# A change to a kernel

A Trainium2 kernel in raw Bass. Each change is traced through the code before it is run; then its result is given, and at the end why.

## The inputs

From the reference program:

~~~python
kernel_name = 'mk_vit_tower_d1_tok_img1024_r4_007efb'
~~~

The reference program's inputs, by name, type and shape:

~~~text
x: float32 [64, 3, 96, 96]
L0_tok_W: float32 [256, 768]
L0_tok_b: float32 [256]
L0_attn_g1: float32 [256]
L0_attn_b1: float32 [256]
L0_attn_Wa: float32 [256, 256]
L0_attn_ba: float32 [256]
L0_attn_Wb: float32 [256, 256]
L0_attn_bb: float32 [256]
L0_attn_Wc: float32 [256, 256]
L0_attn_bc: float32 [256]
L0_attn_g2: float32 [256]
L0_attn_b2: float32 [256]
L0_attn_W1: float32 [256, 1024]
L0_attn_bm1: float32 [1024]
L0_attn_W2: float32 [1024, 256]
L0_attn_bm2: float32 [256]
L0_ffn_w_q: float32 [256, 2048]
L0_ffn_bn_gamma: float32 [2048]
L0_ffn_bn_beta: float32 [2048]
L0_ffn_keys: float32 [8, 64, 2, 128]
L0_ffn_down_embed: float32 [4096, 256]
L0_ffn_up_embed: float32 [4096, 256]
~~~

## The kernel

This version passes the check below. Parts that the changes do not touch are left out, as marked.

~~~python
from contextlib import ExitStack
import numpy as np
import concourse.bass as bass
from concourse import mybir
ALU = mybir.AluOpType
ACT = mybir.ActivationFunctionType
AX_X = mybir.AxisListType.X
F32 = mybir.dt.float32
F16 = mybir.dt.float16
BF16 = mybir.dt.bfloat16
U32 = mybir.dt.uint32
U16 = mybir.dt.uint16
P = 128
IMAGES, SEQ, DIM, PATCH = 64, 36, 256, 768
TOKENS = IMAGES * SEQ
TILES = TOKENS // P
HALVES = 2
BT = 3
BLK = BT * P
BPH = TILES // HALVES // BT
HT = BT * BPH
DC = DIM // P
KC = PATCH // P
HID = 1024
HC = HID // P
HEADS, NKEYS, TOPK = 8, 64, 8
PH = 2 * HEADS
QC = PH * P
PICKS = HEADS * TOPK
EA, EB = 128, 32
GB = 2
GT = GB * P
NBLK = TOKENS // GT
FOLD_AT, SIM_AT, TURN_FIRST, GATE, LAST_SIM = 7, 14, 5, 8, 14
PRE, MID = 10, 13
SHIFT, GROUP = 4, 4
GROUPS = EB // GROUP
RING, RING_MORE = 6, 2
AHEAD = 8
BQ = EB // 2
PAIRS = P // 2
UNIT = 16
X_SCALE = 2.0 ** 11
W_SCALE = 2.0 ** 15
EPS = 1e-5
EXPONENT = 0x7F800000
STEPS = [("Y", 0), ("Y", 1), ("Y", 2), ("tG", 0), ("tG", 1), ("G", 0), ("G", 1), ("tG", 2), ("C", 0), ("G", 2),
         ("tM", 0), ("Ma", 0), ("C", 1), ("Mb", 0), ("C", 2), ("tM", 1), ("Ma", 1), ("tM", 2), ("Mb", 1), ("tF", 0),
         ("T", 0), ("Ma", 2), ("S", 0), ("Mb", 2), ("R", 0), ("tF", 1), ("R", 1), ("tF", 2), ("R", 2)]
INSIDE = {("tG", 0): ("Y", 2, 1), ("C", 1): ("Ma", 0, 4), ("C", 2): ("Mb", 0, 1), ("tM", 1): ("Mb", 0, 2)}
ROW_STEPS = [("Y", 0), ("Y", 1), ("Y", 2), ("G", 0), ("C", 0), ("G", 1), ("G", 2), ("C", 1), ("C", 2),
             ("M", 0), ("M", 1), ("M", 2)]
def numbered(*kinds):
    order = [s for s in STEPS if s[0] in kinds]
    return {s: n for n, s in enumerate(order)}, len(order)
ROW_USE, ROW_USES = numbered("Y", "Mb", "S")
COL_USE, COL_USES = numbered("tG", "tM", "tF", "C")
COLS_USE, COLS_USES = numbered("tG", "tM")
FREE_USE, FREES = numbered("tF", "C")
PART_PRODUCTS = [(w, x, c) for c in range(DC) for w, x in ((0, 0), (0, 1), (1, 0))]
COL_PRODUCTS = [(x, v, c) for x, v in ((0, 0), (0, 1), (1, 0)) for c in range(DC)]
OUT_USE = {}
_n = 0
for _s in STEPS:
    if _s[0] in ("G", "Ma"):
        OUT_USE[_s] = _n
        _n += 3 * DC if _s[0] == "G" else HC
OUT_USES = _n
OB = 3
assert OUT_USES % OB == 0
def vit_tower_kernel(nc, t):
    ctx = ExitStack()
    with ctx:
        def sem(name):
            return ctx.enter_context(nc.semaphore(name))
        def sb(name, shape, dt=F32):
            return ctx.enter_context(nc.sbuf_tensor(name, shape, dt))
        ps = ctx.enter_context(nc.psum_tensor("ps", [P, 8, 512], F32))
        ident = sb("ident", [P, P])
        row_exp = sb("row_exp", [P, PICKS])
        neg_half = sb("neg_half", [P, PH])
        ARENA, FIRST_END, TABLE = 37888, 37376, EB * DC * EA
        arena = sb("arena", [P, FIRST_END + SHIFT * DC * EA + TABLE])
        table_in = arena[:, FIRST_END:FIRST_END + TABLE].rearrange("p (b n) -> p b n", b=EB)
        down_parts = arena[:, FIRST_END + SHIFT * DC * EA:].bitcast(F16) \
            .rearrange("p (b h n) -> p b h n", b=EB, h=2)
        at = [0]
        def carve(*shape, dt=F32):
            n = int(np.prod(shape)) // (1 if dt == F32 else 2)
            v = arena[:, at[0]:at[0] + n]
            at[0] += n
# ... lines 92 to 209 left out
        score = sb("score", [P, HEADS, TOPK])
        pick = sb("pick", [P, HEADS, TOPK], U16)
        places = sb("places", [P, 2, PICKS, 2], U16)
        exps_in = sb("exps_in", [P, PICKS])
        exps = sb("exps", [P, PICKS])
        norm_z = sb("norm_z", [P, HEADS])
        inv_z = sb("inv_z", [P, HEADS])
        keys_xy = sb("keys_xy", [P, 2, PICKS], F16)
        upper = sb("upper", [P, PICKS], F16)
        picks = sb("picks", [P, 2, 3, 2, PICKS])
# ... lines 220 to 227 left out
        def small(*shape):
            n = int(np.prod(shape))
            v = spare_words[:, small_at[0]:small_at[0] + n]
            small_at[0] += n
            assert small_at[0] <= RING_MORE * 512
            return v.rearrange("p (a b) -> p a b", a=shape[0]) if len(shape) == 2 else v
# ... lines 234 to 248 left out
        def ring_slot(i, r, ch):
            return ring[((2 * i + r) * 8 + ch) % RING].rearrange("p (b t) -> p b t", t=16)
        up_store = nc.dram_tensor("up_parts_dram", (P, EB, 2, DIM), F16, kind="Internal").ap()
        def row_slot(j):
            return ps[:, j // 2, (j % 2) * DIM:(j % 2) * DIM + DIM]
        def back_slot(j):
            return ps[:, 2 + j // 2, (j % 2) * DIM:(j % 2) * DIM + DIM]
        def col_slot(c):
            return ps[:, 2 + c, 0:BLK]
        def out_slot(n):
            return ps[:, 4 + n % OB, 0:BLK]
        def weight_slot(m):
            return row_slot(3)[:, 0:P] if m else out_slot(0)[:, 0:P]
# ... lines 262 to 325 left out
        s_sims = sem("sims_in_sbuf")
        s_simsf = sem("sims_in_sbuf_free")
        s_b6 = sem("turn_bank_free")
        s_ones = sem("selector_ready")
        s_d = sem("down_ready")
        s_a = sem("acts_ready")
        s_ex = sem("scores_ready")
        s_em = sem("exponents_ready")
        s_e = sem("exps_ready")
        s_pk = sem("picks_ready")
        s_v = sem("picks_turned")
        s_tv = sem("turned_in_sbuf")
        s_vf = sem("turned_free")
        s_oh = sem("onehots_ready")
        s_g = sem("spread_ready")
        s_gf = sem("spread_multiplied")
        s_hi = sem("product_first_parts_ready")
        s_lo = sem("product_parts_ready")
        s_o = sem("expert_out_ready")
# ... lines 345 to 348 left out
        def _(sp):
# ... lines 350 to 358 left out
            for k in range(BPH):
                sp.wait_ge(s_row, BT * (ROW_USE["Y", k] + 1))
                if k == 0:
                    for j in range(BT):
                        sp.dma_start(patches[:, k, j], t["patches"][BPH, :, j]).then_inc(s_first_patch[j], 16)
                else:
                    sp.dma_start(patches[:, k], t["patches"][BPH + k]).then_inc(s_patch[k], 16)
            def store_rows(hf, k):
                sp.wait_ge(s_xn, hf * BPH + k + 1)
                sp.dma_start(t["resid"][:, (hf * BPH + k) * BT:(hf * BPH + k + 1) * BT, :], embed[:, k]) \
                    .then_inc(s_sp1[k], 16)
                sp.wait_ge(s_colf, hf * FREES + FREE_USE["tF", k] + 2)
                sp.dma_start(t["feat"][:, :, (hf * BPH + k) * BLK:(hf * BPH + k + 1) * BLK], feat[:, k]) \
                    .then_inc(s_sp2[k], 16)
# ... lines 373 to 391 left out
            for k in range(BPH):
                sp.wait_ge(s_sp2[k], 16 * (HALVES + 1))
                sp.wait_ge(s_sp1[k], 16 * (HALVES + 1))
            for r in range(2):
                sp.dma_start(res_row[r], t["resid"][:, r, :]).then_inc(s_res[r], 16)
            def block2(i, par, last):
                for r in range(2):
                    T = 2 * i + r
                    sp.wait_ge(s_of, T + 3)
                    sp.dma_start(t["out"][:, bass.ds(T, 1) if not isinstance(T, int) else slice(T, T + 1), :],
                                 res_row[r].unsqueeze(1)).then_inc(s_st[r], 16)
                    if not last:
                        sp.wait_ge(s_st[r], 16 * i + 16)
                        sp.dma_start(res_row[r].unsqueeze(1),
                                     t["resid"][:, bass.ds(T + 2, 1) if not isinstance(T, int) else slice(T + 2, T + 3), :]) \
                            .then_inc(s_res[r], 16)
            def load2(i, par):
                sp.wait_ge(s_sim, 2 * GB * (i - 1))
                off = i * GT
                sp.dma_start(feat2[:, par], t["feat"][:, :, bass.ds(off, GT) if not isinstance(i, int) else slice(off, off + GT)]) \
                    .then_inc(s_f2[par], 16)
            for i in range(2):
# ... lines 414 to 425 left out
        def _(pool):
            chain = [0]
            def link(ins):
                chain[0] += 1
                ins.then_inc(s_pool, 1)
                pool.wait_ge(s_pool, chain[0])
            link(pool.memset(ident[:, :], 0.0))
            pool.affine_select(out=ident[:, :], in_=ident[:, :], compare_op=ALU.not_equal, fill=1.0,
                               base=0, pattern=[[-1, P]], channel_multiplier=1).then_inc(s_const, 1)
            pool.memset(exps[:, :], 1.0)
            pool.memset(row_exp[:, :], float(np.exp(1.0))).then_inc(s_const, 1)
            pool.memset(neg_half[:, :], -0.5).then_inc(s_const, 1)
            pool.iota(iota8[:, :], pattern=[[1, TOPK]], base=0, channel_multiplier=0,
                      allow_small_or_imprecise_dtypes=True).then_inc(s_const, 1)
            pool.iota(iota_row[:, :], pattern=[[1, EA]], base=0, channel_multiplier=0,
                      allow_small_or_imprecise_dtypes=True).then_inc(s_const, 1)
            pool.wait_ge(s_const, 5)
            def rstd_step(n):
                pool.wait_ge(s_var, n)
                pool.tensor_tensor(rstd[:, :], var_eps[:, :], neg_half[:, 0:BT], ALU.pow).then_inc(s_rstd, 1)
            for hf in range(HALVES):
                nv = [0]
                per_v = 4 * BPH
                def rstd_next():
                    nv[0] += 1
                    rstd_step(hf * per_v + nv[0])
                def centre(k):
                    pool.wait_ge(s_xn, hf * BPH + k + 1)
                    if k == 0:
                        pool.wait_ge(s_rowf, (hf * ROW_USES + ROW_USE["S", 0] + 2) * BT)
                    pool.tensor_tensor(centred[:, k], normed[:, k],
                                       shift.unsqueeze(1).to_broadcast([P, BT, DIM]), ALU.subtract) \
                        .then_inc(s_cen, 1)
                def base(k):
                    pool.wait_ge(s_h2, hf * BPH + BPH)
                    a = resid[:, k]
                    pool.tensor_tensor(a, a, embed[:, k], ALU.add).then_inc(s_pool, 1)
                    pool.wait_ge(s_pool, hf * BPH + k + 1 + chain[0])
                    pool.tensor_tensor(a, a, mlp_bias.unsqueeze(1).to_broadcast([P, BT, DIM]), ALU.add) \
                        .then_inc(s_base, 1)
                for kind, k in ROW_STEPS:
# ... lines 467 to 482 left out
                assert nv[0] == per_v
            for p0, p1, v in ((0, P, 0.0), (0, 1, 1.0), (32, 33, 1.0), (64, 65, 1.0)):
                pool.memset(part_ones[p0:p1, :], v).then_inc(s_ones, 1)
                pool.wait_ge(s_ones, {0: 1, 32: 3, 64: 4}[p0] + (p1 == 1))
            pool.wait_ge(s_fhi, 1)
            pool.tensor_tensor(feat_first[:, 1, :], feat2[:, 0].rearrange("p c n -> p (c n)"),
                               feat_first[:, 0, :], ALU.subtract).then_inc(s_fsplit, 1)
            pool.wait_ge(s_b, 4)
            pool.tensor_tensor(q_scale[:, :], q_vare[:, :], neg_half[:, :], ALU.pow).then_inc(s_bpool, 1)
            def exps_step(T):
                pool.wait_ge(s_ex, T + 1)
                later = score[:, :, 1:TOPK]
                e_in = exps_in[:, :].rearrange("p (h k) -> p h k", h=HEADS)[:, :, 1:TOPK]
                pool.tensor_tensor(e_in, later, score[:, :, 0:1].to_broadcast([P, HEADS, TOPK - 1]),
                                   ALU.subtract).then_inc(s_em, 1)
                pool.wait_ge(s_em, T + 1)
                pool.tensor_tensor(exps[:, :].rearrange("p (h k) -> p h k", h=HEADS)[:, :, 1:TOPK],
                                   row_exp[:, 0:HEADS * (TOPK - 1)].rearrange("p (h k) -> p h k", h=HEADS), e_in,
                                   ALU.pow).then_inc(s_e, 1)
            def split_features(i, parts, par):
                pool.wait_ge(s_fhi, i + 1)
                pool.tensor_tensor(parts[:, 1, :], feat2[:, par].rearrange("p c n -> p (c n)"),
                                   parts[:, 0, :], ALU.subtract).then_inc(s_fsplit, 1)
            def product_rests(i, par, r):
                for ch in range(8):
                    pool.wait_ge(s_hi, (2 * i + r) * 8 + ch + 1)
                    at = r * P + ch % 2 * PAIRS + ch // 2 * UNIT
                    pool.tensor_tensor(act_parts[:, par, :, at:at + 16, 1],
                                       ring_slot(i, r, ch),
                                       act_parts[:, par, :, at:at + 16, 0], ALU.subtract).then_inc(s_lo, 1)
            def block_rests(i, par):
                product_rests(i, par, 0)
                exps_step(2 * i + 2)
                product_rests(i, par, 1)
                if i + 2 < NBLK:
                    split_features(i + 2, feat_parts[par], par)
                exps_step(2 * i + 3)
            split_features(1, feat_parts[1], 1)
            exps_step(0)
            exps_step(1)
            for i in range(NBLK - 1):
                block_rests(i, i % 2)
            product_rests(NBLK - 1, 0, 0)
            product_rests(NBLK - 1, 0, 1)
        @block.scalar
        def _(act):
            act.dma_start(col_par[:, :, :], t["col_par"]).then_inc(s_colpar, 16)
            loads = [("tok_b", tok_bias), ("pos", pos_row), ("mlp_b2", mlp_bias)]
            for name, dst in loads:
                act.dma_start(dst, t[name].to_broadcast([P, DIM])).then_inc(s_bp, 16)
            for name, dst in [("gate_b", gate_bias[:, :, :]),
                              ("mlp_b1", hid_bias[:, :]), ("bn_par", bn_par[:, :, :])]:
# ... lines 535 to 537 left out
            def scale_weights(m, c):
                act.wait_ge(s_wscale, m + 1)
                nc.scalar.activation(raw_w[m][:, c, :], raw_w[m][:, c, :], ACT.Identity,
                                     scale=w_sc[:, m, c:c + 1]).then_inc(s_wwide, 1)
            def first_weights(m, c):
                act.wait_ge(s_wwide, 2 * m + c + 1)
                nc.scalar.activation(part_w[m][:, 0, c, :], raw_w[m][:, c, :], ACT.Copy).then_inc(s_whi, 1)
# ... lines 545 to 548 left out
            for k in range(BPH):
                act.sem_inc(s_sp2[k], 16)
            for hf in range(HALVES):
                for kind, k in STEPS:
                    if kind in ("tG", "tM"):
                        g, n = (0, COLS_USE[kind, k]) if kind == "tG" else (2, COLS_USE[kind, k])
                        act.wait_ge(s_col, hf * COL_USES + COL_USE[kind, k] + 1)
                        if hf * COLS_USES + n:
# ... lines 557 to 564 left out
                    elif kind == "G":
                        if k != 1:
                            act.wait_ge(s_state, hf * BPH + (1 if k == 0 else 2))
                        for n in range(3 * DC):
                            g, e = n // DC, n % DC
# ... lines 570 to 601 left out
            def copy_turned(T):
                act.wait_ge(s_v, T + 1)
                for m in range(2):
                    p0 = m * PAIRS
                    nc.scalar.activation(
                        turned[p0:p0 + PAIRS, :, :, :],
                        ps[p0:p0 + PAIRS, 6, 0:3 * P].rearrange("p (c n) -> p c n", c=3)[:, :, p0:p0 + PAIRS]
                        .unsqueeze(3).to_broadcast([PAIRS, 3, PAIRS, 2]),
                        ACT.Copy).then_inc(s_tv, 1)
                    nc.scalar.activation(turned_w[p0:p0 + PAIRS, :],
                                         ps[p0:p0 + PAIRS, 6, 2 * P + p0:2 * P + p0 + PAIRS],
                                         ACT.Copy).then_inc(s_b6, 1)
            def copy_sims(T, used, first=0, end=2):
                for n in range(first, end):
                    act.wait_ge(s_sim, 2 * T + n + 1)
                    if used and n == 0:
                        act.wait_ge(s_simsf, T - 1)
                    nc.scalar.activation(sims2[T % 2][:, n * 512:(n + 1) * 512], ps[:, 6, :], ACT.Copy) \
                        .then_inc(s_sims, 1)
            def split_features(parts, par, loads):
                act.wait_ge(s_f2[par], loads)
                nc.scalar.activation(parts[:, 0, :], feat2[:, par].rearrange("p c n -> p (c n)"),
                                     ACT.Copy).then_inc(s_fhi, 1)
            def gelus(i, par, first, end):
                for q in range(first, end):
                    act.wait_ge(s_d, 16 * i + q + 1)
                    nc.scalar.activation(acts[:, par, 2 * q:2 * q + 2, :],
                                         ps[:, q % 2, :].rearrange("p (b n) -> p b n", b=2),
                                         ACT.Gelu_apprx_tanh, scale=act_scale[:, 0:1]).then_inc(s_a, 1)
            def product_parts(i, par, r, first, end):
                for ch in range(first, end):
                    act.wait_ge(s_gf, (2 * i + r) * 8 + ch + 1 + 4)
                    at = r * P + ch % 2 * PAIRS + ch // 2 * UNIT
                    nc.scalar.activation(act_parts[:, par, :, at:at + 16, 0],
                                         ring_slot(i, r, ch),
                                         ACT.Copy).then_inc(s_hi, 1)
            act.wait_ge(s_cen, HALVES * BPH)
            act.wait_ge(s_scale, HALVES)
            split_features(feat_first, 0, 16)
            split_features(feat_parts[1], 1, 16)
# ... lines 642 to 645 left out
            for k in range(BPH):
                act.wait_ge(s_sp1[k], 16 * (HALVES + 1))
                act.wait_ge(s_sp2[k], 16 * (HALVES + 1))
            copy_sims(0, False)
            gelus(0, 0, FOLD_AT, SIM_AT)
# ... lines 651 to 656 left out
            def block_of_two(i, par):
                other = 1 - par
                more = i + 1 < NBLK
                product_parts(i, par, 0, 0, 4)
                copy_turned(2 * i + 1)
                product_parts(i, par, 0, 4, 8)
                if i == 0:
                    gelus(1, 1, PRE, MID)
                if more:
                    copy_sims(2 * i + 3, True)
                product_parts(i, par, 1, 0, 4)
                if i and more:
                    gelus(i + 1, other, 0, 1)
                for q, (first, end) in enumerate(((4, 6), (6, 7), (7, 8))):
                    product_parts(i, par, 1, first, end)
                    if i and more:
                        gelus(i + 1, other, q + 1, q + 2)
                if i + 2 < NBLK:
                    split_features(feat_parts[par], par, 16 * (i // 2 + 2))
                if i and more:
                    gelus(i + 1, other, 4, GATE)
                if more:
                    copy_turned(2 * i + 2)
                    gelus(i + 1, other, GATE if i else MID, LAST_SIM)
                if i + 2 < NBLK:
                    copy_sims(2 * i + 4, True, 0, 1)
                if more:
                    gelus(i + 1, other, LAST_SIM, BQ)
                if i + 2 < NBLK:
                    copy_sims(2 * i + 4, True, 1, 2)
# ... lines 687 to 689 left out
        def _(pe):
# ... lines 691 to 698 left out
            for hf in range(HALVES):
                def cols_free(step):
                    order = [x for x in STEPS if x in COL_USE]
                    before = order[order.index(step) - 1]
                    if before in COLS_USE:
                        pe.wait_ge(s_colsb, hf * COLS_USES + COLS_USE[before] + 1)
                    elif step == order[0]:
                        pe.wait_ge(s_colf, hf * FREES + 1)
                    else:
                        pe.wait_ge(s_colf, hf * FREES + FREE_USE[before] + 2)
                def turn(src, kind, k, ready):
                    pe.wait_ge(ready, hf * BPH + k + 1)
                    cols_free((kind, k))
                    for c in range(DC):
                        for j in range(BT):
                            ins = nc.tensor.transpose(col_slot(c)[:, j * P:(j + 1) * P],
                                                      src[:, k, j, c * P:(c + 1) * P], ident[:, :])
                    ins.then_inc(s_col, 1)
                def turn_weight_max(m):
                    pe.wait_ge(s_wmax, m + 1)
                    nc.tensor.matmul(weight_slot(m), w_row_max[:, m:m + 1].to_broadcast([P, P]),
                                     ident[:, :], start=True, stop=True).then_inc(s_wall, 1)
                def rows_free(kind, k, j):
                    pe.wait_ge(s_rowf, (hf * ROW_USES + ROW_USE[kind, k]) * BT + max(j + 1, 2))
                def turn_back(k):
                    pe.wait_ge(s_state, hf * BPH + k + 2)
                    cols_free(("C", k))
                    for j in range(BT):
                        for c in range(DC):
                            ins = nc.tensor.transpose(back_slot(j)[:, c * P:(c + 1) * P],
                                                      state[:, k, c, j * P:(j + 1) * P], ident[:, :])
                    ins.then_inc(s_col, 1)
                def inside(*place):
                    for (kind, k), where in INSIDE.items():
                        if where == place:
                            if kind == "C":
                                turn_back(k)
                            else:
                                turn(normed, kind, k, s_hn if kind == "tG" else s_h2)
                for kind, k in STEPS:
# ... lines 739 to 762 left out
                    elif kind in ("G", "Ma"):
                        pe.wait_ge(s_wlo, 2 if kind == "G" else 4)
                        n_c = COLS_USE["t" + kind[0], k]
                        pe.wait_ge(s_colhi, hf * COLS_USES + n_c + 1)
# ... lines 767 to 813 left out
            def down_piece(i, parts, q, first, end):
                if first == 0:
                    pe.wait_ge(s_a, 16 * i + q + 1)
                for k in range(first, end):
                    b, n = divmod(k, len(PART_PRODUCTS))
                    w, x, c = PART_PRODUCTS[n]
                    ins = nc.tensor.matmul(ps[:, q % 2, b * GT:(b + 1) * GT],
                                           down_parts[:, 2 * q + b, w, c * EA:(c + 1) * EA],
                                           parts[:, x, c * GT:(c + 1) * GT],
                                           start=(n == 0), stop=(n == len(PART_PRODUCTS) - 1))
                if end == 2 * len(PART_PRODUCTS):
                    ins.then_inc(s_d, 1)
            def down(i, parts, first, end):
                for q in range(first, end):
                    down_piece(i, parts, q, 0, 2 * len(PART_PRODUCTS))
            pe.sem_inc(s_a, 2)
            pe.wait_ge(s_rowf, (HALVES * ROW_USES + 1) * BT)
            pe.wait_ge(s_b, 2)
            for c in range(DC):
                ins = nc.tensor.matmul(back_slot(0)[:, c * P:(c + 1) * P], delta[:, c:c + 1].to_broadcast([P, P]),
                                       ident[:, :], start=True, stop=True)
            ins.then_inc(s_bpe, 1)
            pe.wait_ge(s_split, HALVES * GROUPS)
            pe.wait_ge(s_fsplit, 1)
            down(0, feat_first, 0, 2)
# ... lines 839 to 868 left out
            def bank6_free(turns, sim_halves):
                if turns:
                    pe.wait_ge(s_b6, 2 * turns)
                if sim_halves:
                    pe.wait_ge(s_sims, sim_halves)
            def sim_bias_parts(n, first):
                return nc.tensor.matmul(ps[:, 6, :], part_ones[:, :], bias_parts[:, n * 512:(n + 1) * 512],
                                        start=first, stop=not first)
            def sim(i, par, r, n, bias_first=True):
                turns = 2 * i - 1 + r if i else 0
                if r == 0 and n == 0 and i:
                    pe.wait_ge(s_fsplit, i + 1)
# ... lines 881 to 885 left out
                                           w_sim[:, c, n * 512:(n + 1) * 512],
                                           start=(c == 0 and not bias_first),
                                           stop=(c == DC - 1 and bias_first))
                if not bias_first:
                    pe.wait_ge(s_bias, 2)
                    pe.wait_ge(s_ones, 4)
                    ins = sim_bias_parts(n, False)
                ins.then_inc(s_sim, 1)
            def turn_picks(i, r, sim_halves):
                pe.wait_ge(s_pk, 2 * i + r + 1)
                pe.wait_ge(s_vf, 2 * i + r + 1)
                bank6_free(2 * i + r, sim_halves)
                for m in range(3):
                    ins = nc.tensor.transpose(ps[:, 6, m * P:(m + 1) * P],
                                              picks[:, r, m, :, :].rearrange("p a b -> p (a b)"), ident[:, :])
                ins.then_inc(s_v, 1)
            def spread(i, r, u):
                if u % 2 == 0:
                    pe.wait_ge(s_oh, 2 * (2 * i + r) + u // 2 + 1)
# ... lines 905 to 915 left out
            def up(i, par, r, first, end):
                if first == 0:
                    pe.wait_ge(s_lo, (2 * i + r) * 8 + 8 + RING)
                    pe.wait_ge(s_of, 2 * i + r + 2)
                for b in range(first, end):
                    for n, (x, w) in enumerate(((0, 0), (0, 1), (1, 0))):
                        ins = nc.tensor.matmul(ps[:, 7, r * DIM:(r + 1) * DIM],
                                               act_parts[:, par, b, r * P:(r + 1) * P, x],
                                               up_parts[:, b, w, :], start=(b == 0 and n == 0),
                                               stop=(b == EB - 1 and n == 2))
                if end == EB:
                    ins.then_inc(s_o, 1)
# ... lines 928 to 940 left out
            def block_of_two(i, par):
                other = 1 - par
                more = i + 1 < NBLK
                for u in range(4):
                    spread(i, 0, u)
                    if i:
                        up(i - 1, other, 1, 2 * u, 2 * u + 2)
                    if u == 1:
                        turn_picks(i, 1, 4 * i + (6 if more else 4))
                if i:
                    up(i - 1, other, 1, 8, 16)
                else:
                    down(1, feat_parts[1], PRE, MID)
                if more:
                    sim(i + 1, other, 1, 0)
                if i:
                    up(i - 1, other, 1, 16, EB)
                if more:
                    sim(i + 1, other, 1, 1)
                if i == 0:
                    pe.wait_ge(s_up, 16)
                if more:
                    up(i, par, 0, 0, EB)
                for u in range(4):
                    spread(i, 1, u)
                    if not more:
                        up(i, par, 0, u, u + 1)
                    elif i:
                        down_piece(i + 1, feat_parts[other], u // 2, u % 2 * 6, u % 2 * 6 + 6)
                if not more:
                    up(i, par, 0, 4, EB)
                    up(i, par, 1, 0, EB)
                if more:
                    if i:
                        down(i + 1, feat_parts[other], 2, GATE)
                    turn_picks(i + 1, 0, 4 * i + 8)
                    down(i + 1, feat_parts[other], GATE if i else MID, LAST_SIM)
                if i + 2 < NBLK:
                    sim(i + 2, par, 0, 0)
                if more:
                    down(i + 1, feat_parts[other], LAST_SIM, BQ)
                if i + 2 < NBLK:
                    sim(i + 2, par, 0, 1)
# ... lines 984 to 986 left out
        def _(dve):
            V = nc.vector
            V.memset(flat_w[:, :], 0.0).then_inc(s_dve, 1)
            def take_wait():
                return V.memset(spare[:, :], 0.0)
            for k in range(BPH):
                dve.sem_inc(s_sp1[k], 16)
            dve.wait_ge(s_bp, 48)
            V.tensor_tensor(tok_bias, tok_bias, pos_row, ALU.add).then_inc(s_b, 1)
            dve.wait_ge(s_b, 1)
            done = [1]
            def link(ins):
                done[0] += 1
                ins.then_inc(s_dve, 1)
                dve.wait_ge(s_dve, done[0])
# ... lines 1002 to 1012 left out
            V.tensor_tensor(col_sc.rearrange("p (m g) c -> p m g c", g=2), par,
                            col_up.unsqueeze(2).to_broadcast([P, 2, 2, DC]), ALU.mult).then_inc(s_bound, 1)
            def weight_row(m, c):
                return V.tensor_reduce(w_row[:, m, c:c + 1], raw_w[m][:, c, :], AX_X, ALU.max,
                                       apply_absolute_value=True)
            def weight_row_max(m):
                link(V.tensor_tensor(w_row[:, m, :], w_row[:, m, :], col_down[:, m, :], ALU.mult))
                V.scalar_tensor_tensor(out=w_row_max[:, m:m + 1], in0=w_row[:, m, 0:1], scalar=2.0 ** -60,
                                       in1=w_row[:, m, 1:2], op0=ALU.max, op1=ALU.max).then_inc(s_wmax, 1)
            def weight_scale(m):
                dve.wait_ge(s_wall, m + 1)
                one = slice(m, m + 1)
                link(V.tensor_reduce(w_all[:, one], weight_slot(m), AX_X, ALU.max))
                link(V.tensor_scalar(w_pow[:, one].bitcast(U32), w_all[:, one].bitcast(U32), EXPONENT, None,
                                     ALU.bitwise_and))
                link(V.tensor_scalar(w_inv[:, one].bitcast(U32), w_pow[:, one].bitcast(U32), EXPONENT, None,
                                     ALU.bitwise_xor))
                V.tensor_scalar(w_out[:, one], w_pow[:, one], 2.0 ** -14, None, ALU.mult)
                link(V.tensor_scalar(w_up[:, one], w_inv[:, one], 2.0 ** 13, None, ALU.mult))
                V.tensor_scalar(w_sc[:, m, :], col_down[:, m, :], w_up[:, one], None, ALU.mult).then_inc(s_wscale, 1)
# ... lines 1033 to 1037 left out
            def weight_rests(m, c):
                dve.wait_ge(s_whi, 2 * m + c + 1)
                V.tensor_tensor(part_w[m][:, 1, c, :], raw_w[m][:, c, :], part_w[m][:, 0, c, :], ALU.subtract) \
                    .then_inc(s_wlo, 1)
            def mlp_row(c):
                dve.wait_ge(s_mlp1, 16)
                link(weight_row(1, c))
            for hf in range(HALVES):
                n_var = [0]
                def norm(src, dst, ready, meanwhile=None):
# ... lines 1048 to 1053 left out
                    link(ins)
                    V.tensor_scalar(var_eps[:, :], mv[:, :, 1], EPS, None, ALU.add).then_inc(s_var, 1)
                    n_var[0] += 1
                    if meanwhile is not None:
# ... lines 1058 to 1066 left out
                def col_rests(kind, k):
                    n = COLS_USE[kind, k]
                    dve.wait_ge(s_colhi, hf * COLS_USES + n + 1)
                    V.tensor_tensor(cols[:, n % 2, 1, :], col_wide, cols[:, n % 2, 0, :], ALU.subtract) \
                        .then_inc(s_collo, 1)
                def split_table(g):
                    b = EB - GROUP * (g + 1)
                    src = table_in[:, b:b + GROUP, :]
                    link(V.tensor_scalar(down_parts[:, b:b + GROUP, 0, :], src, table_scale[:, 0:1], None, ALU.mult))
                    V.scalar_tensor_tensor(out=down_parts[:, b:b + GROUP, 1, :], in0=src,
                                           scalar=table_scale[:, 0:1], in1=down_parts[:, b:b + GROUP, 0, :],
                                           op0=ALU.mult, op1=ALU.subtract).then_inc(s_split, 1)
                    dve.wait_ge(s_split, hf * GROUPS + g + 1)
                for kind, k in ROW_STEPS:
                    if kind == "Y":
                        for j in range(BT):
                            dve.wait_ge(s_row, (hf * ROW_USES + ROW_USE[kind, k]) * BT + max(j + 1, 2))
                            if j == 0:
                                dve.wait_ge(s_sp1[k], hf * 16 + 16)
                            V.tensor_tensor(embed[:, k, j, :], row_slot(j), tok_bias, ALU.add).then_inc(s_rowf, 1)
                        first = hf == 0 and k == 0
                        if first:
# ... lines 1089 to 1122 left out
                    elif kind == "C":
                        dve.wait_ge(s_col, hf * COL_USES + COL_USE[kind, k] + 1)
                        V.tensor_tensor(resid[:, k, 0:2, :], resid[:, k, 0:2, :],
                                        ps[:, 2, :].rearrange("p (j n) -> p j n", j=2), ALU.add).then_inc(s_dve, 1)
                        done[0] += 1
                        V.tensor_tensor(resid[:, k, 2, :], resid[:, k, 2, :], back_slot(2), ALU.add) \
# ... lines 1129 to 1164 left out
                assert n_var[0] == 4 * BPH
            dve.wait_ge(s_colf, HALVES * FREES + 1)
            link(V.tensor_reduce(mean_c[:, :], sums[:, :, :], AX_X, ALU.add))
            link(V.tensor_scalar(mean_c[:, :], mean_c[:, :], 1.0 / (TOKENS * X_SCALE), None, ALU.mult))
            V.tensor_tensor(delta[:, :], mean_c[:, :], first_col[:, 0, :], ALU.subtract).then_inc(s_b, 1)
            dve.wait_ge(s_b, 2)
            dve.wait_ge(s_bpe, 1)
            dve.wait_ge(s_mom, HALVES * BPH)
            for c in range(DC):
                ins = V.tensor_scalar(outer[:, c, :], back_slot(0), delta[:, c:c + 1], None, ALU.mult)
# ... lines 1175 to 1181 left out
            for h in range(PH):
                dve.wait_ge(s_mom, HALVES * BPH + h + 1)
                if h:
                    dve.wait_ge(s_qvf, h)
# ... lines 1186 to 1188 left out
            dve.wait_ge(s_qvf, PH)
            V.tensor_scalar(q_vare[:, :], q_var[:, :], EPS, None, ALU.add).then_inc(s_b, 1)
            dve.wait_ge(s_const, 5)
            dve.wait_ge(s_bpool, 1)
# ... lines 1193 to 1199 left out
            V.tensor_tensor(sims_odd.rearrange("p (h n) -> p h n", h=PH), keys_t,
                            q_shift[:, :].unsqueeze(2).to_broadcast([P, PH, NKEYS]), ALU.mult).then_inc(s_b, 1)
            link(V.tensor_scalar(out_scale[:, :], powers[:, 0:1], 2.0 ** -17, None, ALU.mult))
            link(V.tensor_tensor(out_scale[:, :], out_scale[:, :], powers[:, 1:2], ALU.mult))
# ... lines 1204 to 1210 left out
            for k in range(BPH):
                dve.wait_ge(s_sp1[k], 16 * (HALVES + 1))
                dve.wait_ge(s_sp2[k], 16 * (HALVES + 1))
            link(take_wait())
            start_chain = done[0]
            def top_keys(T, lk):
                sims = sims2[T % 2]
                dve.wait_ge(s_sims, 2 * T + (1 if T == 0 else 2))
                take_wait()
                for h in range(PH):
                    if T == 0 and h == HEADS:
                        dve.wait_ge(s_sims, 2)
                        V.memset(spare_half[:, :], 0.0)
                    ins = V.max(top_v[:, h, :], sims[:, h * NKEYS:(h + 1) * NKEYS])
                lk(ins)
                V.tensor_tensor(pair_sums.rearrange("p h (a b) -> p h a b", a=TOPK),
                                         top_v[:, 0:HEADS, :].unsqueeze(3).to_broadcast([P, HEADS, TOPK, TOPK]),
                                         top_v[:, HEADS:PH, :].unsqueeze(2).to_broadcast([P, HEADS, TOPK, TOPK]),
                                         ALU.add)
                for h in range(PH):
                    ins = V.max_index(top_i[:, h, :], top_v[:, h, :], sims[:, h * NKEYS:(h + 1) * NKEYS])
                lk(ins)
                V.tensor_scalar(top_f[:, 0:HEADS, :], top_i[:, 0:HEADS, :], 2.0, None, ALU.mult)
                V.tensor_copy(top_f[:, HEADS:PH, :], top_i[:, HEADS:PH, :])
            def top_pairs(par, lk, between=None):
                picked, picked4, picked2 = picked_2[par], picked4_2[par], picked2_2[par]
                for h in range(HEADS):
                    ins = V.max(score[:, h, :], pair_sums[:, h, :])
                lk(ins)
                take_wait().then_inc(s_ex, 1)
                for h in range(HEADS):
                    ins = V.max_index(pick[:, h, :], score[:, h, :], pair_sums[:, h, :])
                if between is not None:
                    final(*between)
                lk(ins)
                flat = pick[:, :, :].rearrange("p h k -> p (h k)").unsqueeze(2).to_broadcast([P, PICKS, 2])
                V.tensor_scalar(places[:, 0], flat, 3, None, ALU.logical_shift_right)
                lk(V.tensor_scalar(places[:, 1], flat, TOPK - 1, None, ALU.bitwise_and))
                n = 2 * PICKS
                lk(V.tensor_tensor(picked.rearrange("p n (i j) -> p n i j", j=2),
                                   iota8[:, :].rearrange("p (i j) -> p i j", j=2).unsqueeze(1)
                                   .to_broadcast([P, n, TOPK // 2, 2]),
                                   places[:, :, :, :].rearrange("p a n j -> p (a n) j").unsqueeze(2)
                                   .to_broadcast([P, n, TOPK // 2, 2]), ALU.is_equal))
                by_head = picked.rearrange("p (h k) j -> p h k j", h=PH)
                lk(V.tensor_tensor(by_head, by_head,
                                   top_f[:, :, :].unsqueeze(2).to_broadcast([P, PH, TOPK, TOPK]), ALU.mult))
                lk(V.tensor_tensor(picked4, picked[:, :, 0:4], picked[:, :, 4:8], ALU.add))
                lk(V.tensor_tensor(picked2, picked4[:, :, 0:2], picked4[:, :, 2:4], ALU.add))
                lk(V.tensor_tensor(keys_xy[:, :, :].rearrange("p a n -> p (a n)"), picked2[:, :, 0],
                                   picked2[:, :, 1], ALU.add))
            def experts(r, lk):
                twice_x, key_y = keys_xy[:, 0, :], keys_xy[:, 1, :]
                lk(V.tensor_scalar(upper[:, :], key_y, float(EB), None, ALU.is_ge))
                V.tensor_tensor(picks[:, r, 0, :, :], twice_x.unsqueeze(1).to_broadcast([P, 2, PICKS]),
                                upper[:, :].unsqueeze(1).to_broadcast([P, 2, PICKS]), ALU.add) \
                    .then_inc(s_simsf, 1)
                V.scalar_tensor_tensor(out=picks[:, r, 1, :, :],
                                       in0=upper[:, :].unsqueeze(1).to_broadcast([P, 2, PICKS]), scalar=-float(EB),
                                       in1=key_y.unsqueeze(1).to_broadcast([P, 2, PICKS]),
                                       op0=ALU.mult, op1=ALU.add)
            def weights(T, r, lk):
                dve.wait_ge(s_e, T + 1)
                e3 = exps[:, :].rearrange("p (h k) -> p h k", h=HEADS)
                lk(V.tensor_reduce(norm_z[:, :], e3, AX_X, ALU.add))
                lk(V.reciprocal(inv_z[:, :], norm_z[:, :]))
                for m in range(2):
                    ins = V.scalar_tensor_tensor(out=picks[:, r, 2, m, :].rearrange("p (h k) -> p h k", h=HEADS),
                                                 in0=e3, scalar=W_SCALE,
                                                 in1=inv_z[:, :].unsqueeze(2).to_broadcast([P, HEADS, TOPK]),
                                                 op0=ALU.mult, op1=ALU.mult)
                ins.then_inc(s_pk, 1)
            def hots(T, lk):
                dve.wait_ge(s_tv, 2 * T + 2)
                dve.wait_ge(s_b6, 2 * T + 2)
                V.tensor_tensor(wt_lo[:, :, :], turned_w.unsqueeze(2).to_broadcast([P, PAIRS, 2]),
                                wt_hi, ALU.subtract).then_inc(s_vf, 1)
                def pairwise(v):
                    return v.rearrange("p t (n j) -> p t n j", j=2)
                def of_pick(v, n):
                    return v.unsqueeze(2).to_broadcast([P, PAIRS, n // 2, 2])
                def places_row(n):
                    return iota_row[:, 0:n].rearrange("p (n j) -> p n j", j=2).unsqueeze(1) \
                        .to_broadcast([P, PAIRS, n // 2, 2])
                b_hi, b_lo = pairwise(hot_b_hi), pairwise(hot_b_lo)
                lk(V.tensor_tensor(b_lo, places_row(EB), of_pick(at_b, EB), ALU.is_equal))
                V.tensor_tensor(pairwise(hot_a), places_row(EA), of_pick(at_a, EA), ALU.is_equal)
                wt_2, wt_2lo = of_pick(wt_hi, EB), of_pick(wt_lo[:, :, :], EB)
                for p0 in range(0, PAIRS, PAIRS // 2):
                    half = slice(p0, p0 + PAIRS // 2)
                    lk(V.tensor_tensor(b_hi[:, half], b_lo[:, half], wt_2[:, half], ALU.mult))
                    V.tensor_tensor(b_lo[:, half], b_lo[:, half], wt_2lo[:, half], ALU.mult).then_inc(s_oh, 1)
            def products(i, par, r):
                dve.wait_ge(s_a, 16 * i + 16 + 2)
                for ch in range(PAIRS // 8):
                    dve.wait_ge(s_g, (2 * i + r) * 8 + ch + 1)
                    dve.wait_ge(s_lo, (2 * i + r) * 8 + ch + 1)
                    at = r * P + ch % 2 * PAIRS + ch // 2 * UNIT
                    V.scalar_tensor_tensor(out=ring_slot(i, r, ch),
                                           in0=acts[:, par, :, at:at + 16], scalar=prod_scale[:, 0:1],
                                           in1=ps[:, 2 + ch % 4, :].rearrange("p (t b) -> p b t", b=EB),
                                           op0=ALU.mult, op1=ALU.mult).then_inc(s_gf, 1)
            def final(i, r):
                T = 2 * i + r
                dve.wait_ge(s_o, T + 1)
                dve.wait_ge(s_res[r], 16 * i + 16)
                V.scalar_tensor_tensor(out=res_row[r], in0=ps[:, 7, r * DIM:(r + 1) * DIM],
                                       scalar=out_scale[:, 0:1], in1=res_row[r], op0=ALU.mult,
                                       op1=ALU.add).then_inc(s_of, 1)
            def linker(first):
                n = [0]
                def lk(ins):
                    n[0] += 1
                    ins.then_inc(s_dve, 1)
                    dve.wait_ge(s_dve, first + n[0])
                return lk, n
            lk, n = linker(start_chain)
            def block_of_two(i, par):
                T = 2 * i
                more = i + 1 < NBLK
                products(i, par, 0)
                if more:
                    top_keys(T + 2, lk)
                    top_pairs(0, lk, (i - 1, 1) if i else None)
                    experts(0, lk)
                hots(T + 1, lk)
                if not more:
                    final(i - 1, 1)
                products(i, par, 1)
                if more:
                    top_keys(T + 3, lk)
                    weights(T + 2, 0, lk)
                    top_pairs(1, lk)
                    experts(1, lk)
                final(i, 0)
                if more:
                    hots(T + 2, lk)
                    weights(T + 3, 1, lk)
            top_keys(0, lk)
            top_pairs(0, lk)
            experts(0, lk)
            top_keys(1, lk)
            weights(0, 0, lk)
            top_pairs(1, lk)
            experts(1, lk)
            hots(0, lk)
            weights(1, 1, lk)
            for i in range(NBLK):
                block_of_two(i, i % 2)
            final(NBLK - 1, 1)
def kernel(x, L0_tok_W, L0_tok_b, L0_attn_g1, L0_attn_b1, L0_attn_Wa, L0_attn_ba, L0_attn_Wb, L0_attn_bb,
           L0_attn_Wc, L0_attn_bc, L0_attn_g2, L0_attn_b2, L0_attn_W1, L0_attn_bm1, L0_attn_W2, L0_attn_bm2,
           L0_ffn_w_q, L0_ffn_bn_gamma, L0_ffn_bn_beta, L0_ffn_keys, L0_ffn_down_embed, L0_ffn_up_embed):
    import concourse.bacc as bacc
    from concourse.bass_utils import run_bass_kernel_spmd
    def rows(w):
        w = np.asarray(w)
        return w.reshape(-1, P, w.shape[1]).transpose(1, 0, 2)
    def columns(v):
        return np.asarray(v).reshape(-1, P).T
# ... lines 1371 to 1399 left out
    t = {k[3:]: nc.dram_tensor(k, v.shape, mybir.dt.from_np(v.dtype), kind="ExternalInput").ap()
         for k, v in arrays.items()}
    t["resid"] = nc.dram_tensor("resid_dram", (P, TILES, DIM), F32, kind="Internal").ap()
    t["feat"] = nc.dram_tensor("feat_dram", (P, DC, TOKENS), F32, kind="Internal").ap()
    out = nc.dram_tensor("out", (TOKENS, DIM), F32, kind="ExternalOutput").ap()
# ... lines 1405 to 1409 left out
~~~

## The check

Each version is built for the chip and then run in the instruction-level simulator with its race detector on. The run must end, and the outputs must be finite and agree with the reference within bounds. A version can fail by a data race, a semaphore race, a deadlock, NaN or inf, wrong values, a read of memory that it has not written, or a refusal by the build. The simulator fills memory that was never written with NaN and refuses most reads of bytes that still belong to an earlier tile. The race detector takes semaphore waits and drains, with what follows from them, as order. Queue order serves between TensorE's matmuls and transposes, except in the row-tile case below; on another engine it does not order a compute instruction's write after an earlier compute instruction's read, whatever the distance. It also counts as data races, when nothing orders them, two engines on one PSUM bank and 32-partition quadrant, reads included; two matmuls from different row tiles of one tiling mode into one bank and quadrant; and two Pool instructions in which different Q7 cores both read or both write the same 16 partitions, the cores being counted from each operand's start partition. A wait on an engine's compute instruction covers its earlier compute instructions. Most reads of SBUF or PSUM bytes last written under another tensor's name are refused, padding included.

## Change 1, to the kernel above

~~~diff
--- before.py
+++ after.py
@@ -78,6 +78,7 @@
         ps = ctx.enter_context(nc.psum_tensor("ps", [P, 8, 512], F32))
         ident = sb("ident", [P, P])
         row_exp = sb("row_exp", [P, PICKS])
+        neg_one = sb("neg_one", [P, HEADS])
         neg_half = sb("neg_half", [P, PH])
         ARENA, FIRST_END, TABLE = 37888, 37376, EB * DC * EA
         arena = sb("arena", [P, FIRST_END + SHIFT * DC * EA + TABLE])
@@ -332,7 +333,8 @@
         s_ex = sem("scores_ready")
         s_em = sem("exponents_ready")
         s_e = sem("exps_ready")
-        s_pk = sem("picks_ready")
+        s_ab = sem("pick_places_ready")
+        s_pk = sem("pick_weights_ready")
         s_v = sem("picks_turned")
         s_tv = sem("turned_in_sbuf")
         s_vf = sem("turned_free")
@@ -434,6 +436,7 @@
                                base=0, pattern=[[-1, P]], channel_multiplier=1).then_inc(s_const, 1)
             pool.memset(exps[:, :], 1.0)
             pool.memset(row_exp[:, :], float(np.exp(1.0))).then_inc(s_const, 1)
+            pool.memset(neg_one[:, :], -1.0)
             pool.memset(neg_half[:, :], -0.5).then_inc(s_const, 1)
             pool.iota(iota8[:, :], pattern=[[1, TOPK]], base=0, channel_multiplier=0,
                       allow_small_or_imprecise_dtypes=True).then_inc(s_const, 1)
@@ -489,6 +492,7 @@
                                feat_first[:, 0, :], ALU.subtract).then_inc(s_fsplit, 1)
             pool.wait_ge(s_b, 4)
             pool.tensor_tensor(q_scale[:, :], q_vare[:, :], neg_half[:, :], ALU.pow).then_inc(s_bpool, 1)
+            chain[0] += HALVES * BPH
             def exps_step(T):
                 pool.wait_ge(s_ex, T + 1)
                 later = score[:, :, 1:TOPK]
@@ -499,6 +503,22 @@
                 pool.tensor_tensor(exps[:, :].rearrange("p (h k) -> p h k", h=HEADS)[:, :, 1:TOPK],
                                    row_exp[:, 0:HEADS * (TOPK - 1)].rearrange("p (h k) -> p h k", h=HEADS), e_in,
                                    ALU.pow).then_inc(s_e, 1)
+            def weights(T, r):
+                e3 = exps[:, :].rearrange("p (h k) -> p h k", h=HEADS)
+                pool.wait_ge(s_e, T + 1)
+                if T > 1:
+                    pool.wait_ge(s_v, T - 1)
+                by_4 = exps_in[:, 0:HEADS * 4].rearrange("p (h k) -> p h k", h=HEADS)
+                by_2 = exps_in[:, HEADS * 4:HEADS * 6].rearrange("p (h k) -> p h k", h=HEADS)
+                link(pool.tensor_tensor(by_4, e3[:, :, 0:4], e3[:, :, 4:8], ALU.add))
+                link(pool.tensor_tensor(by_2, by_4[:, :, 0:2], by_4[:, :, 2:4], ALU.add))
+                link(pool.tensor_tensor(norm_z[:, :], by_2[:, :, 0], by_2[:, :, 1], ALU.add))
+                link(pool.tensor_scalar(norm_z[:, :], norm_z[:, :], 1.0 / W_SCALE, None, ALU.mult))
+                link(pool.tensor_tensor(inv_z[:, :], norm_z[:, :], neg_one[:, :], ALU.pow))
+                pool.tensor_tensor(picks[:, r, 2, :, :].rearrange("p m (h k) -> p m h k", h=HEADS),
+                                   e3.unsqueeze(1).to_broadcast([P, 2, HEADS, TOPK]),
+                                   inv_z[:, :].unsqueeze(1).unsqueeze(3).to_broadcast([P, 2, HEADS, TOPK]),
+                                   ALU.mult).then_inc(s_pk, 1)
             def split_features(i, parts, par):
                 pool.wait_ge(s_fhi, i + 1)
                 pool.tensor_tensor(parts[:, 1, :], feat2[:, par].rearrange("p c n -> p (c n)"),
@@ -513,13 +533,16 @@
             def block_rests(i, par):
                 product_rests(i, par, 0)
                 exps_step(2 * i + 2)
+                weights(2 * i + 2, 0)
                 product_rests(i, par, 1)
                 if i + 2 < NBLK:
                     split_features(i + 2, feat_parts[par], par)
                 exps_step(2 * i + 3)
+                weights(2 * i + 3, 1)
             split_features(1, feat_parts[1], 1)
-            exps_step(0)
-            exps_step(1)
+            for T in range(2):
+                exps_step(T)
+                weights(T, T)
             for i in range(NBLK - 1):
                 block_rests(i, i % 2)
             product_rests(NBLK - 1, 0, 0)
@@ -892,6 +915,7 @@
                     ins = sim_bias_parts(n, False)
                 ins.then_inc(s_sim, 1)
             def turn_picks(i, r, sim_halves):
+                pe.wait_ge(s_ab, 2 * i + r + 1)
                 pe.wait_ge(s_pk, 2 * i + r + 1)
                 pe.wait_ge(s_vf, 2 * i + r + 1)
                 bank6_free(2 * i + r, sim_halves)
@@ -1232,8 +1256,11 @@
                 lk(ins)
                 V.tensor_scalar(top_f[:, 0:HEADS, :], top_i[:, 0:HEADS, :], 2.0, None, ALU.mult)
                 V.tensor_copy(top_f[:, HEADS:PH, :], top_i[:, HEADS:PH, :])
-            def top_pairs(par, lk, between=None):
+            def top_pairs(T, lk, between=None):
+                par = T % 2
                 picked, picked4, picked2 = picked_2[par], picked4_2[par], picked2_2[par]
+                if T:
+                    dve.wait_ge(s_em, T)
                 for h in range(HEADS):
                     ins = V.max(score[:, h, :], pair_sums[:, h, :])
                 lk(ins)
@@ -1268,18 +1295,7 @@
                 V.scalar_tensor_tensor(out=picks[:, r, 1, :, :],
                                        in0=upper[:, :].unsqueeze(1).to_broadcast([P, 2, PICKS]), scalar=-float(EB),
                                        in1=key_y.unsqueeze(1).to_broadcast([P, 2, PICKS]),
-                                       op0=ALU.mult, op1=ALU.add)
-            def weights(T, r, lk):
-                dve.wait_ge(s_e, T + 1)
-                e3 = exps[:, :].rearrange("p (h k) -> p h k", h=HEADS)
-                lk(V.tensor_reduce(norm_z[:, :], e3, AX_X, ALU.add))
-                lk(V.reciprocal(inv_z[:, :], norm_z[:, :]))
-                for m in range(2):
-                    ins = V.scalar_tensor_tensor(out=picks[:, r, 2, m, :].rearrange("p (h k) -> p h k", h=HEADS),
-                                                 in0=e3, scalar=W_SCALE,
-                                                 in1=inv_z[:, :].unsqueeze(2).to_broadcast([P, HEADS, TOPK]),
-                                                 op0=ALU.mult, op1=ALU.mult)
-                ins.then_inc(s_pk, 1)
+                                       op0=ALU.mult, op1=ALU.add).then_inc(s_ab, 1)
             def hots(T, lk):
                 dve.wait_ge(s_tv, 2 * T + 2)
                 dve.wait_ge(s_b6, 2 * T + 2)
@@ -1331,7 +1347,7 @@
                 products(i, par, 0)
                 if more:
                     top_keys(T + 2, lk)
-                    top_pairs(0, lk, (i - 1, 1) if i else None)
+                    top_pairs(T + 2, lk, (i - 1, 1) if i else None)
                     experts(0, lk)
                 hots(T + 1, lk)
                 if not more:
@@ -1339,22 +1355,18 @@
                 products(i, par, 1)
                 if more:
                     top_keys(T + 3, lk)
-                    weights(T + 2, 0, lk)
-                    top_pairs(1, lk)
+                    top_pairs(T + 3, lk)
                     experts(1, lk)
                 final(i, 0)
                 if more:
                     hots(T + 2, lk)
-                    weights(T + 3, 1, lk)
             top_keys(0, lk)
             top_pairs(0, lk)
             experts(0, lk)
             top_keys(1, lk)
-            weights(0, 0, lk)
             top_pairs(1, lk)
             experts(1, lk)
             hots(0, lk)
-            weights(1, 1, lk)
             for i in range(NBLK):
                 block_of_two(i, i % 2)
             final(NBLK - 1, 1)
~~~

### Trace

1. Hunks in order.
- `neg_one` [P, 8] F32 is added (32 bytes per partition).
- Semaphore `s_ab` is added. `s_pk` keeps its variable.
- A Pool memset of `neg_one` is added without an increment.
- `chain[0] += HALVES * BPH` is added before `exps_step`.
- Pool `weights(T, r)` is added. It touches `exps`, `exps_in`, `norm_z`, `inv_z`, `neg_one`, `picks[:, r, 2]`, `s_e`, `s_v`, `s_pool` and `s_pk`.
- `block_rests` and the Pool prologue call it after each `exps_step`.
- PE `turn_picks` also waits on `s_ab`.
- `top_pairs` takes T, derives `par` and waits for `s_em >= T`.
- `experts` now increments `s_ab`. The DVE `weights` and its calls go, with the wait on `s_e` and two `lk` waits each time.

2. Does the Pool counter match? The first `link` (ident) leaves `chain[0]` = 1. TILES = 18, so BPH = 3, and `base` increments `s_pool` once for each (hf, k), waiting for `hf*3+k+1+1`, at most 7. After six calls `s_pool` is 7, and the chain becomes 1 + 6 = 7. The first `link` in `weights` makes it 8 and waits for 8. Lines 467 to 482 are left out, but the wait in `base` already fixes the count at one increment per call. Consistent.

3. Is `neg_one` written before it is read? Its memset sits before `neg_half`'s, which increments `s_const`, and Pool waits for `s_const >= 5`. That wait covers the earlier instruction. The growth is 32 bytes; the full total cannot be formed. One more semaphore is small.

4. Shapes and legality. `exps_in` has 64 columns: `by_4` takes 0:32 as [8, 4], `by_2` takes 32:48 as [8, 2]. The sums give [P, 8]. The final product has output [P, 2, 8, 8], with `e3.unsqueeze(1)` as [P, 1, 8, 8] and `inv_z` as [P, 1, 8, 1], both broadcast. Three free dimensions appear already in the DVE `tensor_tensor` on `picked`, and the instruction form has three-dimensional patterns. All operands are F32 SBUF, so GpSimd's ban on PSUM is kept. Pool `pow` between tensors is used already by `q_scale`.

5. Values. Column 0 of each head in `exps` is 1.0 from the memset; the others are exp of non-positive differences, so the sum lies in 1 to 8. Multiplied by 2^-15 (exact) and raised to -1, it gives 2^15/sum. Times `exps` this is the old `W_SCALE * e / z`, apart from rounding. No zero and no NaN. `by_4` overwrites words of `exps_in` that are read only after being written.

6. Pool's own hazards. Does `by_4` overwrite `exps_in` while the `pow` reads it? `pool.wait_ge(s_e, T + 1)` is on that `pow`. Every later step is linked. The last product reads `exps` and `inv_z` and only increments `s_pk`. The next `exps_step` rewrites `exps` by `pow`, but after `pool.wait_ge(s_em, T + 1)` on a later Pool instruction, which covers the product. `e_in` is overwritten after `by_4` and `by_2` have been read under links. `inv_z` is rewritten after further links. All operands start at partition 0, so each Q7 core keeps its own 16 partitions.

7. `picks[:, r, 2]` against PE. Tile T reuses the half of T-2, and `turn_picks` for T-2 brings `s_v` to T-1. For T = 2 the wait is 1, for T = 9 it is 8, for T = 17 it is 16. Tiles 0 and 1 have no earlier reader. PE then waits for `s_pk >= T+1` and `s_ab >= T+1`. The `s_ab` increment is on the last write of `experts`, covering the first.

8. `score`: DVE used to be held by `s_e`. Now `top_pairs(T)` waits for `s_em >= T`, which is `exps_step(T-1)`'s subtraction, the only Pool read of `score`. That closes it for T = 1, 2 and 17. The second `exps_step` instruction reads `row_exp` and `e_in` alone.

9. The old `s_pk` carried more: it was incremented after `hots(T-1)`, so PE and then Act learned that `hots(T-1)` had finished. `s_ab` comes earlier, since `experts(1)` precedes `hots(T+2)`, and `s_vf` is on the first instruction of `hots`. Can `copy_turned(T)` overwrite `turned` while `hots(T-1)` still reads it? `copy_turned(2i+1)` follows `product_parts(i, par, 0, 0, 4)` on Act, whose waits on `s_gf` reach `products(i, par, 0)` of the same block; on DVE that is behind `hots(2i)`, so the wait covers it. `copy_turned(2i+2)` follows all of `product_parts(i, par, 1, ...)`, whose `s_gf` comes from `products(i, par, 1)`, behind `hots(2i+1)`. `turned_w` is covered the same way. The lead of 4 in the wait is matched by initial increments in lines left out; without such an offset the wait would be for later products still. Ordered.

10. Did removed `lk` waits separate two `hots`? In middle blocks the `lk` calls in `top_keys` lie between. In the last block, i = 8, only `products(8, 0, 0)` lies between `hots(16)` and `hots(17)`, which writes `wt_lo` and `b_lo`. `products` waits on `s_g` through chunk 8; `spread` waits on `s_oh` up to 2·16 + u//2 + 1, and part of `spread` is left out. The printed wait reaches 34 at u = 2, the second-half increment of `hots(16)`, its last instruction. So DVE to PE to DVE orders them.

11. Other DVE neighbours. `top_keys` to `top_pairs` directly: `pair_sums` is covered by the `lk` on the last `max_index`; `top_f` is read several `lk` later. The pair for T+2 already ran so. `picks[:, r, 0:2]` is rewritten by `experts` after `hots(T-2)`, which waits on `s_tv`, hence on `s_v`. Ring reuse stays under `s_lo`.

12. Deadlock, block i. Pool runs `product_rests(i,0)`, which needs Act past `copy_turned(2i+1)`, hence `turn_picks(i,1)`, hence `s_pk >= 2i+2`. That is `weights(2i+1)`, earlier in Pool's order, behind `exps_step(2i+1)`, which waits on `s_ex >= 2i+2` from the DVE block before. `weights(2i+2)` needs `turn_picks(i,0)`, already past. `top_pairs(2i+3)` needs `s_em >= 2i+3`, which Pool gives right after `product_rests(i,0)` and `s_ex >= 2i+3`. `weights(2i+3)` needs `turn_picks(i,1)`, past. `turn_picks(i+1,0)` needs `weights(2i+2)`; DVE reaches `hots(2i+2)` only afterwards. Prologue: `top_pairs(1)` needs `exps_step(0)`, fed by `top_pairs(0)`. The last block calls neither step, and 18 `s_pk` increments meet the last wait, 18. No cycle.

13. Weighing. The counters match, each new read has an ordered writer, and the orders once carried by DVE `s_pk` and `s_e` are replaced. The riskiest new access is Act's overwrite of `turned`, closed by `act.wait_ge(s_gf, ...)` ahead of `copy_turned`; next comes the rewrite of `score`, closed by `dve.wait_ge(s_em, T)`. What remains is risk in lines left out. The forecast is a pass.

Verdict before the run: it passes the check (chance of passing: 85 in 100).

### Result

The version passed the check. It also gave the right result on a Trainium2 chip.

## Why change 1 passed

A near version failed with a data race:

~~~text
RaceCondition: Single-core race (core 0)
WRITE(score) without proper synchronization with prior op READ(score) which is Pool instruction #63, but this WRITE is only synchronized with Pool instructions through #61.
Prior Instruction I-316 :  PL TensorTensor wait:S[scores_ready]>=1 out=[dt.float32@exps_in_set+1:[[64, 128], [8, 8], [1, 7]]] in=[dt.float32@score_set+1:[[64, 128], [8, 8], [1, 7]], dt.float32@score_set:[[64, 128], [8, 8], [0, 7]]] op=AluOpType.subtract  update:S[exponents_ready]++1
Current Instruction I-12943 : DVE Max out=[dt.float32@score_set:[[64, 128], [1, 8]]] in=[dt.float32@arena_set+36608:[[46592, 128], [1, 64]]] 
~~~

From that version to this one:

~~~diff
--- before.py
+++ after.py
@@ -1257,6 +1257,9 @@
                 V.tensor_scalar(top_f[:, 0:HEADS, :], top_i[:, 0:HEADS, :], 2.0, None, ALU.mult)
                 V.tensor_copy(top_f[:, HEADS:PH, :], top_i[:, HEADS:PH, :])
-            def top_pairs(par, lk, between=None):
+            def top_pairs(T, lk, between=None):
+                par = T % 2
                 picked, picked4, picked2 = picked_2[par], picked4_2[par], picked2_2[par]
+                if T:
+                    dve.wait_ge(s_em, T)
                 for h in range(HEADS):
                     ins = V.max(score[:, h, :], pair_sums[:, h, :])
@@ -1345,5 +1348,5 @@
                 if more:
                     top_keys(T + 2, lk)
-                    top_pairs(0, lk, (i - 1, 1) if i else None)
+                    top_pairs(T + 2, lk, (i - 1, 1) if i else None)
                     experts(0, lk)
                 hots(T + 1, lk)
@@ -1353,5 +1356,5 @@
                 if more:
                     top_keys(T + 3, lk)
-                    top_pairs(1, lk)
+                    top_pairs(T + 3, lk)
                     experts(1, lk)
                 final(i, 0)
~~~

The place most easily broken is the reuse of `score`. DVE rewrites it with `V.max(score[:, h, :], pair_sums[:, h, :])` for every tile, and Pool's subtraction in `exps_step` reads it. In the kernel before the change, DVE's `weights` waited with `dve.wait_ge(s_e, T + 1)` and ran before the next `top_pairs`. `s_e` sits on the `pow` after that subtraction, so the old wait covered the read. Moving `weights` to Pool removed the wait.

The near version had nothing in its place. Its message names Pool's read in I-316, which waits for `scores_ready` >= 1 and so belongs to `exps_step(0)`, and DVE's Max I-12943. DVE was ordered after Pool #61 only, and the read is #63. The write is likely the Max of `top_pairs(1)`; the message gives no tile.

Here `if T:` with `dve.wait_ge(s_em, T)` waits for the increment of that very read, tile T-1's subtraction. The callers pass `T + 2` and `T + 3` so that the count follows the tile. The rule is the check's: a write after another engine's read needs a semaphore. The Trainium skill likewise says that engines are unsynchronised and order comes only through semaphores. The chip result was right; the near version on a chip is not run.

The trace in hindsight. The forecast was right. Step 8 decided it: it found that `s_e` had held DVE, and that `s_em >= T` covers "the only Pool read of `score`", the read in the message. Step 13 ranks the overwrite of `turned` above `score`, though the near version's run broke on `score`. Step 12 leaves out the wait of `top_pairs(2i+2)` for `s_em >= 2i+2`; `exps_step(2i+1)`, at the end of Pool's previous block, or in its prologue for i = 0, meets it. Step 9 rests on left-out initial increments for the lead of 4, and steps 2 and 10 touch left-out lines while resting on printed waits. The pass settles, in the simulator, the doubts on `picks`, `turned` and deadlock.

To carry over. When work that held a cross-engine wait moves to another engine, list every buffer that the wait protected, including ones the moved code never touches, and find for each rewrite a wait that covers the last read by the tile that used the same buffer or half before.
